# Rescheduling of the last tile's MLP steps and clock-warming matmuls on a three-slot PSUM ring

A Trainium2 kernel in raw Bass, reviewed for correctness before it was run.

## The reference

~~~python
import numpy as np
import jax
import jax.numpy as jnp
def _softmax(x, axis=-1):
    return jax.nn.softmax(x, axis=axis)
def _gelu(x):
    return jax.nn.gelu(x, approximate=True)
def _silu(x):
    return jax.nn.silu(x)
def _sigmoid(x):
    return jax.nn.sigmoid(x)
def _layernorm(x, axis=-1, eps=1e-05):
    m = jnp.mean(x, axis=axis, keepdims=True)
    v = jnp.var(x, axis=axis, keepdims=True)
    return (x - m) / jnp.sqrt(v + eps)
def _scatter_add(tgt, idx, src, axis=0):
    return tgt.at[idx].add(src)
def _segment_sum(src, seg, n):
    return jax.ops.segment_sum(src, seg, n)
kernel_name = 'mk_dlrm_tower_d1_rec_r8_315771'
def setup_inputs(seed: int=0):
    np.random.seed(seed)
    _w = jnp.asarray
    def _rec_inputs():
        import jax
        import jax.numpy as jnp
        _tk = jax.random.key(seed)
        ids = jnp.stack([jax.random.randint(jax.random.fold_in(_tk, 200 + f), (512,), 0, v, jnp.int32) for f, v in enumerate([12500, 1250, 125000, 12500, 12500, 1250, 1000, 1000, 12500, 1000, 12500, 1250, 12500, 1250, 1000, 12500, 1000, 1000, 1000, 1250, 1250, 12500, 1250, 1250, 1250, 1250])], axis=1)
        tbl_0 = 0.05 * jax.random.normal(jax.random.fold_in(_tk, 500 + 0), (12500, 128), jnp.float32)
        tbl_1 = 0.05 * jax.random.normal(jax.random.fold_in(_tk, 500 + 1), (1250, 128), jnp.float32)
        tbl_2 = 0.05 * jax.random.normal(jax.random.fold_in(_tk, 500 + 2), (125000, 128), jnp.float32)
        tbl_3 = 0.05 * jax.random.normal(jax.random.fold_in(_tk, 500 + 3), (12500, 128), jnp.float32)
        tbl_4 = 0.05 * jax.random.normal(jax.random.fold_in(_tk, 500 + 4), (12500, 128), jnp.float32)
        tbl_5 = 0.05 * jax.random.normal(jax.random.fold_in(_tk, 500 + 5), (1250, 128), jnp.float32)
        tbl_6 = 0.05 * jax.random.normal(jax.random.fold_in(_tk, 500 + 6), (1000, 128), jnp.float32)
        tbl_7 = 0.05 * jax.random.normal(jax.random.fold_in(_tk, 500 + 7), (1000, 128), jnp.float32)
        tbl_8 = 0.05 * jax.random.normal(jax.random.fold_in(_tk, 500 + 8), (12500, 128), jnp.float32)
        tbl_9 = 0.05 * jax.random.normal(jax.random.fold_in(_tk, 500 + 9), (1000, 128), jnp.float32)
        tbl_10 = 0.05 * jax.random.normal(jax.random.fold_in(_tk, 500 + 10), (12500, 128), jnp.float32)
        tbl_11 = 0.05 * jax.random.normal(jax.random.fold_in(_tk, 500 + 11), (1250, 128), jnp.float32)
        tbl_12 = 0.05 * jax.random.normal(jax.random.fold_in(_tk, 500 + 12), (12500, 128), jnp.float32)
        tbl_13 = 0.05 * jax.random.normal(jax.random.fold_in(_tk, 500 + 13), (1250, 128), jnp.float32)
        tbl_14 = 0.05 * jax.random.normal(jax.random.fold_in(_tk, 500 + 14), (1000, 128), jnp.float32)
        tbl_15 = 0.05 * jax.random.normal(jax.random.fold_in(_tk, 500 + 15), (12500, 128), jnp.float32)
        tbl_16 = 0.05 * jax.random.normal(jax.random.fold_in(_tk, 500 + 16), (1000, 128), jnp.float32)
        tbl_17 = 0.05 * jax.random.normal(jax.random.fold_in(_tk, 500 + 17), (1000, 128), jnp.float32)
        tbl_18 = 0.05 * jax.random.normal(jax.random.fold_in(_tk, 500 + 18), (1000, 128), jnp.float32)
        tbl_19 = 0.05 * jax.random.normal(jax.random.fold_in(_tk, 500 + 19), (1250, 128), jnp.float32)
        tbl_20 = 0.05 * jax.random.normal(jax.random.fold_in(_tk, 500 + 20), (1250, 128), jnp.float32)
        tbl_21 = 0.05 * jax.random.normal(jax.random.fold_in(_tk, 500 + 21), (12500, 128), jnp.float32)
        tbl_22 = 0.05 * jax.random.normal(jax.random.fold_in(_tk, 500 + 22), (1250, 128), jnp.float32)
        tbl_23 = 0.05 * jax.random.normal(jax.random.fold_in(_tk, 500 + 23), (1250, 128), jnp.float32)
        tbl_24 = 0.05 * jax.random.normal(jax.random.fold_in(_tk, 500 + 24), (1250, 128), jnp.float32)
        tbl_25 = 0.05 * jax.random.normal(jax.random.fold_in(_tk, 500 + 25), (1250, 128), jnp.float32)
        _rk = jax.random.fold_in(_tk, 7)
        r_dense_features = 7.22013e-05 + 1.00017 * jax.random.normal(jax.random.fold_in(_rk, 101), (512, 128), jnp.float32)
        W_top1 = 0.0456912 * jax.random.normal(jax.random.fold_in(_tk, 801), (479, 512), jnp.float32)
        W_top2 = 0.0441942 * jax.random.normal(jax.random.fold_in(_tk, 802), (512, 256), jnp.float32)
        W_top3 = 0.0625 * jax.random.normal(jax.random.fold_in(_tk, 803), (256, 1), jnp.float32)
        b_top1 = jnp.zeros((512,), jnp.float32)
        b_top2 = jnp.zeros((256,), jnp.float32)
        return (r_dense_features, ids, tbl_0, tbl_1, tbl_2, tbl_3, tbl_4, tbl_5, tbl_6, tbl_7, tbl_8, tbl_9, tbl_10, tbl_11, tbl_12, tbl_13, tbl_14, tbl_15, tbl_16, tbl_17, tbl_18, tbl_19, tbl_20, tbl_21, tbl_22, tbl_23, tbl_24, tbl_25, W_top1, b_top1, W_top2, b_top2, W_top3)
    r_dense_features, ids, tbl_0, tbl_1, tbl_2, tbl_3, tbl_4, tbl_5, tbl_6, tbl_7, tbl_8, tbl_9, tbl_10, tbl_11, tbl_12, tbl_13, tbl_14, tbl_15, tbl_16, tbl_17, tbl_18, tbl_19, tbl_20, tbl_21, tbl_22, tbl_23, tbl_24, tbl_25, W_top1, b_top1, W_top2, b_top2, W_top3 = _rec_inputs()
    def _L0_rec_setup():
        import jax, jax.numpy as jnp
        import numpy as np
        FEATURE_NUM = 27
        key = jax.random.key(seed)
        k1, k2 = jax.random.split(key)
        B, N, D = (8192, FEATURE_NUM - 1, 128)
        dense_features = jax.random.normal(k1, (B, D), dtype=jnp.float32)
        sparse_features = jax.random.normal(k2, (B, N, D), dtype=jnp.float32)
        return {'dense_features': dense_features, 'sparse_features': sparse_features}
    _L0_rec_all = _L0_rec_setup()
    _L0_rec_in = {k: v for k, v in _L0_rec_all.items() if k in ()}
    del _L0_rec_all
    return {'r_dense_features': r_dense_features, 'ids': ids, 'tbl_0': tbl_0, 'tbl_1': tbl_1, 'tbl_2': tbl_2, 'tbl_3': tbl_3, 'tbl_4': tbl_4, 'tbl_5': tbl_5, 'tbl_6': tbl_6, 'tbl_7': tbl_7, 'tbl_8': tbl_8, 'tbl_9': tbl_9, 'tbl_10': tbl_10, 'tbl_11': tbl_11, 'tbl_12': tbl_12, 'tbl_13': tbl_13, 'tbl_14': tbl_14, 'tbl_15': tbl_15, 'tbl_16': tbl_16, 'tbl_17': tbl_17, 'tbl_18': tbl_18, 'tbl_19': tbl_19, 'tbl_20': tbl_20, 'tbl_21': tbl_21, 'tbl_22': tbl_22, 'tbl_23': tbl_23, 'tbl_24': tbl_24, 'tbl_25': tbl_25, 'W_top1': W_top1, 'b_top1': b_top1, 'W_top2': W_top2, 'b_top2': b_top2, 'W_top3': W_top3}
def reference(r_dense_features, ids, tbl_0, tbl_1, tbl_2, tbl_3, tbl_4, tbl_5, tbl_6, tbl_7, tbl_8, tbl_9, tbl_10, tbl_11, tbl_12, tbl_13, tbl_14, tbl_15, tbl_16, tbl_17, tbl_18, tbl_19, tbl_20, tbl_21, tbl_22, tbl_23, tbl_24, tbl_25, W_top1, b_top1, W_top2, b_top2, W_top3):
    import jax
    import jax.numpy as jnp
    def _L0_rec_ref(dense_features, sparse_features):
        import jax, jax.numpy as jnp
        import numpy as np
        FEATURE_NUM = 27
        combined = jnp.concatenate([dense_features[:, None, :], sparse_features], axis=1)
        interactions = jnp.einsum('bfd,bgd->bfg', combined, combined)
        iu, ju = jnp.triu_indices(FEATURE_NUM, k=1)
        return interactions[:, iu, ju]
    e = jnp.stack([tbl_0[ids[:, 0]], tbl_1[ids[:, 1]], tbl_2[ids[:, 2]], tbl_3[ids[:, 3]], tbl_4[ids[:, 4]], tbl_5[ids[:, 5]], tbl_6[ids[:, 6]], tbl_7[ids[:, 7]], tbl_8[ids[:, 8]], tbl_9[ids[:, 9]], tbl_10[ids[:, 10]], tbl_11[ids[:, 11]], tbl_12[ids[:, 12]], tbl_13[ids[:, 13]], tbl_14[ids[:, 14]], tbl_15[ids[:, 15]], tbl_16[ids[:, 16]], tbl_17[ids[:, 17]], tbl_18[ids[:, 18]], tbl_19[ids[:, 19]], tbl_20[ids[:, 20]], tbl_21[ids[:, 21]], tbl_22[ids[:, 22]], tbl_23[ids[:, 23]], tbl_24[ids[:, 24]], tbl_25[ids[:, 25]]], axis=1)
    z = _L0_rec_ref(r_dense_features, e)
    z = z.reshape(z.shape[0], -1)
    h = jnp.concatenate([z, r_dense_features], axis=1)
    h = jnp.maximum(h @ W_top1 + b_top1, 0.0)
    h = jnp.maximum(h @ W_top2 + b_top2, 0.0)
    y = h @ W_top3
    return y
_drawn_inputs = setup_inputs
def setup_inputs(seed=0):
    import zlib
    import numpy as np
    out = dict(_drawn_inputs(seed))
    spreads = {'b_top1': (0.0, 0.1), 'b_top2': (0.0, 0.1)}
    factors = {}
    for name, (base, spread) in spreads.items():
        noise = np.random.default_rng([zlib.crc32(name.encode()), seed]).standard_normal(out[name].shape)
        drawn = base * np.exp(spread * noise) if base else spread * noise
        out[name] = jnp.asarray(drawn.astype(out[name].dtype))
    for name, factor in factors.items():
        out[name] = (out[name] * factor).astype(out[name].dtype)
    return out
~~~

## The kernel before

This version passed the check below.

~~~python
import concourse.bass as bass
from concourse import mybir
from contextlib import ExitStack
def dlrm_tower(nc, ids, picked_ids, dense, tables, w1_pairs, w1_dense, b1, w2, b2, w3, out):
    fp32 = mybir.dt.float32
    fp32r = mybir.dt.float32r
    int32 = mybir.dt.int32
    ALU = mybir.AluOpType
    ACT = mybir.ActivationFunctionType
    P = 128
    BATCH = out.shape[1]
    TILES = BATCH // P
    D = dense.shape[1]
    NT = len(tables)
    NF = NT + 1
    QUAD = 4
    NS = picked_ids.shape[0]
    TS = TILES - picked_ids.shape[1] // P
    picked_tables = tables[NT - NS:]
    TROWS = 125
    CHUNKS = [tbl.shape[0] // TROWS for tbl in picked_tables]
    KMAX = max(CHUNKS)
    MADE = [n - 1 for n in CHUNKS]
    SLOTS = 12
    LOADS = 3
    PARTS = 3
    SHIFTS = NF // 2
    PITCH = NF + SHIFTS
    KI = 9
    KP = NF // KI
    H1, H2 = w1_dense.shape[1], w2.shape[1]
    M1, M2 = H1 // P, H2 // P
    BLK = 32
    QUADRANTS = P // BLK
    def quads(t):
        n = NF if t < TS else NF - NS
        return [range(f, min(f + QUAD, n)) for f in range(0, n, QUAD)]
    STEPS = {
        (0, "start"): [("select", 0)],
        (0, 1): [("select", 1)],
        (0, 2): [("select", 2)],
        (0, 3): [("select", 3)],
        (0, 4): [("select", 4)],
        (0, 5): [("select", 5)],
        (0, 6): [("select", 6)],
        (0, "gram"): [("select", 7), ("pairs", 0), ("dense", 0)],
        (1, 0): [("layer1", 0), ("select", 8)],
        (1, 4): [("layer2", 0)],
        (2, 0): [("layer3", 0)],
        (2, 1): [("pairs", 1), ("dense", 1)],
        (2, 2): [("layer1", 1)],
        (2, 4): [("layer2", 1)],
        (3, 0): [("layer3", 1)],
        (3, 1): [("pairs", 2), ("dense", 2), ("layer1", 2)],
        (3, 3): [("layer2", 2), ("layer3", 2), ("dense", 3)],
        (3, "gram"): [("warm", 9), ("pairs", 3), ("layer1", 3), ("layer2", 3), ("layer3", 3)],
    }
    def steps_after(t, q):
        return STEPS.get((t, q), [])
    RING = 3
    turn = {}
    for t, q in [(0, "start")] + [(t, q) for t in range(TILES) for q in [*range(len(quads(t))), "mid", "gram"]]:
        if q in range(len(quads(t))):
            turn["quad", t, q] = len(turn)
        for step in steps_after(t, q):
            if step[0] in ("select", "layer3"):
                turn[step] = len(turn)
    ctx = ExitStack()
    with ctx:
        def sb(name, shape, dt=fp32):
            return ctx.enter_context(nc.sbuf_tensor(name, shape, dt))
        def ps(name, shape):
            return ctx.enter_context(nc.psum_tensor(name, shape, fp32))
        def sem(name):
            return ctx.enter_context(nc.semaphore(name))
        ids_sb = sb("ids_sb", [P, TILES, NT], mybir.dt.int32)
        dense_sb = sb("dense_sb", [P, TILES, D])
        emb = [sb(f"emb{t}", [P, quads(t)[-1][-1], D]) for t in range(TILES)]
        identity = sb("identity", [P, P])
        feat_t = sb("feat_t", [P, TILES, P * NF + BLK - NF])
        feat_v = feat_t[:, :, 0:P * NF].rearrange("p t (b f) -> p t b f", f=NF)
        pairs = sb("pairs", [P, BLK * PITCH])
        packed = sb("packed", [P, 2, NF * SHIFTS])
        pairs_t = sb("pairs_t", [KI * SHIFTS, KP, P])
        h1_t = sb("h1_t", [P, M1, P])
        h2_t = sb("h2_t", [P, TILES, M2, P])
        ids_all = sb("ids_all", [P, LOADS, (TILES - TS) * P], int32)
        row_int = [sb(f"row_int{k}", [TROWS, k], int32) for k in sorted(set(CHUNKS))]
        row_of = {k: sb(f"row_of{k}", [TROWS, k]) for k in sorted(set(CHUNKS))}
        table_raw = sb("table_raw", [TROWS, LOADS, KMAX * D])
        table_hi = sb("table_hi", [TROWS, PARTS, KMAX * D], fp32r)
        table_lo = sb("table_lo", [TROWS, PARTS, KMAX * D], fp32r)
        distance = sb("distance", [TROWS, 2, (TILES - TS) * P])
        last_hot = sb("last_hot", [TROWS, 2, (TILES - TS) * P], fp32r)
        one_hot = sb("one_hot", [TROWS, SLOTS, (TILES - TS) * P], fp32r)
        y_row = sb("y_row", [1, BATCH])
        w1p_sb = sb("w1p_sb", [KI * SHIFTS, KP, H1])
        w1d_sb = sb("w1d_sb", [P, H1])
        w2_sb = sb("w2_sb", [P, M1, H2])
        w3_sb = sb("w3_sb", [P, M2])
        b1_sb = sb("b1_sb", [P, M1])
        b2_sb = sb("b2_sb", [P, M2])
        ring = [ps(f"ring{i}", [P, QUAD, P]) for i in range(RING)]
        gram_ps = ps("gram_ps", [P, BLK, BLK])
        pairs_t_ps = ps("pairs_t_ps", [P, QUAD, P])
        mlp_ps = [ps(f"mlp_ps{i}", [P, QUAD, P]) for i in range(2)]
        h1_ps = [mlp_ps[m % 2][:, m // 2, :] for m in range(M1)]
        h2_ps = [mlp_ps[0][:, M1 // 2, :], pairs_t_ps[:, KP, :]]
        ids_in = sem("ids_in")
        dense_in = sem("dense_in")
        weights_in = sem("weights_in")
        identity_zero = sem("identity_zero")
        identity_ready = sem("identity_ready")
        tail_zero = sem("tail_zero")
        gathered = [[sem(f"gathered_{t}_{q}") for q in range(len(quads(t)))] for t in range(TILES)]
        ring_filled = sem("ring_filled")
        ring_copied = sem("ring_copied")
        rows_numbered = sem("rows_numbered")
        row_of_ready = sem("row_of_ready")
        ids_all_in = [sem(f"ids_all_in{i}") for i in range(LOADS)]
        table_in = [sem(f"table_in{i}") for i in range(LOADS)]
        hi_ready = sem("hi_ready")
        lo_ready = sem("lo_ready")
        one_hot_ready = sem("one_hot_ready")
        one_hot_used = sem("one_hot_used")
        ids_all_used = sem("ids_all_used")
        distance_ready = sem("distance_ready")
        last_hot_ready = sem("last_hot_ready")
        gram_ready = sem("gram_ready")
        pairs_ready = sem("pairs_ready")
        packed_ready = sem("packed_ready")
        pairs_transposed = sem("pairs_transposed")
        pairs_t_ready = sem("pairs_t_ready")
        h1_summed = sem("h1_summed")
        h1_ready = [sem("h1_ready_dve"), sem("h1_ready_act")]
        h2_summed = sem("h2_summed")
        h2_ready = [sem("h2_ready_dve"), sem("h2_ready_act")]
        y_out = sem("y_out")
        block = ctx.enter_context(nc.Block())
        @block.sync
        def _(sp):
            sp.dma_start(ids_sb[:], ids).then_inc(ids_in, 16)
            def load_table(s):
                if s >= LOADS:
                    sp.wait_ge(ids_all_used, s - LOADS + 1)
                    sp.wait_ge(last_hot_ready, s - LOADS + 1)
                sp.dma_start(ids_all[:, s % LOADS, :],
                             picked_ids[s:s + 1, :].to_broadcast([P, picked_ids.shape[1]])).then_inc(
                                 ids_all_in[s % LOADS], 16)
                n = CHUNKS[s]
                rows = picked_tables[s].rearrange("(p k) d -> p (k d)", k=n)
                for a, b in ((0, 112), (112, TROWS)):
                    sp.dma_start(table_raw[a:b, s % LOADS, 0:n * D], rows[a:b, :]).then_inc(
                        table_in[s % LOADS], 16)
            load_table(0)
            sp.dma_start(dense_sb[:], dense.rearrange("(t p) d -> p t d", p=P)).then_inc(dense_in, 16)
            for s in range(1, NS):
                load_table(s)
                if s == LOADS + 2:
                    for dst, src in ((w1p_sb[:], w1_pairs), (w1d_sb[:], w1_dense),
                                     (w2_sb[:], w2.rearrange("(k p) n -> p k n", p=P)),
                                     (b1_sb[:], b1), (b2_sb[:], b2), (w3_sb[:], w3)):
                        sp.dma_start(dst, src).then_inc(weights_in, 16)
            sp.wait_ge(ring_copied, len(turn))
            sp.dma_start(out, y_row[:]).then_inc(y_out, 16)
            sp.wait_ge(y_out, 16)
        @block.gpsimd
        def _(pool):
            nc.gpsimd.memset(feat_t[:, :, P * NF:], 0.0).then_inc(tail_zero, 1)
            nc.gpsimd.memset(identity[:], 0.0).then_inc(identity_zero, 1)
            for rows in row_int:
                nc.gpsimd.iota(rows[:], pattern=[[1, rows.shape[1]]], base=0,
                               channel_multiplier=rows.shape[1]).then_inc(rows_numbered, 1)
            pool.wait_ge(identity_zero, 1)
            nc.gpsimd.affine_select(out=identity[:], in_=identity[:], compare_op=ALU.not_equal, fill=1.0,
                                    base=0, pattern=[[-1, P]], channel_multiplier=1).then_inc(identity_ready, 1)
            pool.wait_ge(ids_in, 16)
            for t in range(TILES):
                for q, features in enumerate(quads(t)):
                    for f in features:
                        if f > 0:
                            pool.indirect_dma_start(
                                emb[t][:, f - 1, :], None, tables[f - 1],
                                bass.IndirectOffsetOnAxis(ap=ids_sb[:, t, f - 1:f], axis=0),
                            ).then_inc(gathered[t][q], 16)
        @block.vector
        def _(dve):
            def make_one_hot(s):
                n, before = CHUNKS[s], sum(MADE[:s])
                dve.wait_ge(ids_all_in[s % LOADS], 16 * (s // LOADS + 1))
                for k in range(MADE[s]):
                    if k == (n - 2 if s == 0 else 2):
                        dve.wait_ge(hi_ready, s + 1)
                        nc.vector.tensor_tensor(table_lo[:, s % PARTS, 0:n * D], table_raw[:, s % LOADS, 0:n * D],
                                                table_hi[:, s % PARTS, 0:n * D].bitcast(fp32),
                                                ALU.subtract).then_inc(lo_ready, 1)
                    c = before + k
                    if c >= SLOTS:
                        dve.wait_ge(one_hot_used, c - SLOTS + 1)
                    last = nc.vector.tensor_scalar(one_hot[:, c % SLOTS, :], ids_all[0:TROWS, s % LOADS, :],
                                                   row_of[n][:, k:k + 1], None, ALU.is_equal)
                    last.then_inc(one_hot_ready, 1)
                dve.wait_ge(one_hot_ready, before + MADE[s])
                dve.wait_ge(lo_ready, s + 1)
                dve.sem_inc(ids_all_used, 1)
            def layer1(t):
                if t == 0:
                    dve.wait_ge(weights_in, 96)
                dve.wait_ge(h1_summed, 2 * t + 1)
                for m in range(0, M1, 2):
                    nc.vector.tensor_scalar(h1_t[:, m, :], h1_ps[m], b1_sb[:, m:m + 1], 0.0,
                                            ALU.add, ALU.max).then_inc(h1_ready[0], 1)
            def layer2(t):
                dve.wait_ge(h2_summed, M2 * t + 1)
                nc.vector.tensor_scalar(h2_t[:, t, 0, :], h2_ps[0], b2_sb[:, 0:1], 0.0,
                                        ALU.add, ALU.max).then_inc(h2_ready[0], 1)
            def take_steps(t, q):
                for step, i in steps_after(t, q):
                    if step == "select" and i + 1 < NS:
                        make_one_hot(i + 1)
                    if step == "layer1":
                        layer1(i)
                    if step == "layer2":
                        layer2(i)
            dve.wait_ge(rows_numbered, len(row_int))
            for rows in row_int:
                last = nc.vector.tensor_copy(row_of[rows.shape[1]][:], rows[:])
                last.then_inc(row_of_ready, 1)
            dve.wait_ge(row_of_ready, len(row_int))
            make_one_hot(0)
            take_steps(0, "start")
            for t in range(TILES):
                for q in range(len(quads(t))):
                    take_steps(t, q)
                take_steps(t, "mid")
                dve.wait_ge(gram_ready, t + 1)
                if t >= 1:
                    dve.wait_ge(packed_ready, t)
                by_j = gram_ps[:].rearrange("p g j -> p j g")
                to_j = pairs[:].rearrange("p (i j) -> p j i", j=PITCH)
                nc.vector.transpose(to_j[:, 1:NF, :], by_j[:, 1:NF, :])
                nc.vector.transpose(to_j[:, NF:PITCH, :], by_j[:, 0:SHIFTS, :]).then_inc(pairs_ready, 1)
                dve.wait_ge(pairs_ready, t + 1)
                if t >= 2:
                    dve.wait_ge(pairs_transposed, t - 1)
                rows = pairs[:, 1:1 + NF * (PITCH + 1)].rearrange("p (i s) -> p i s", i=NF)
                nc.vector.tensor_copy(packed[:, t % 2, :].rearrange("p (i s) -> p i s", i=NF),
                                      rows[:, :, 0:SHIFTS]).then_inc(packed_ready, 1)
                take_steps(t, "gram")
        @block.scalar
        def _(act):
            def round_table(s):
                act.wait_ge(table_in[s % LOADS], 32 * (s // LOADS + 1))
                if s >= PARTS:
                    act.wait_ge(ring_filled, turn["select", s - PARTS] + 1)
                nc.scalar.copy(table_hi[:, s % PARTS, 0:CHUNKS[s] * D],
                               table_raw[:, s % LOADS, 0:CHUNKS[s] * D]).then_inc(hi_ready, 1)
            def make_last_hot(s):
                k = CHUNKS[s] - 1
                act.wait_ge(ids_all_in[s % LOADS], 16 * (s // LOADS + 1))
                if s >= 2:
                    act.wait_ge(last_hot_ready, s - 1)
                nc.scalar.activation(distance[:, s % 2, :], ids_all[0:TROWS, s % LOADS, :], ACT.Square,
                                     bias=row_of[CHUNKS[s]][:, k:k + 1], scale=-1.0).then_inc(distance_ready, 1)
                act.wait_ge(distance_ready, s + 1)
                nc.scalar.activation(last_hot[:, s % 2, :], distance[:, s % 2, :], ACT.Relu,
                                     bias=1.0, scale=-1.0).then_inc(last_hot_ready, 1)
            def copy_selected(s):
                n = turn["select", s]
                act.wait_ge(ring_filled, n + 1)
                nc.scalar.copy(feat_v[:, TS:TILES, :, NF - NS + s],
                               ring[n % RING][:, 0:TILES - TS, :]).then_inc(ring_copied, 1)
            def copy_pairs(t):
                act.wait_ge(pairs_transposed, t + 1)
                nc.scalar.copy(pairs_t[:], pairs_t_ps[0:KI * SHIFTS, 0:KP, :]).then_inc(pairs_t_ready, 1)
            def layer1(t):
                if t == 0:
                    act.wait_ge(weights_in, 96)
                act.wait_ge(h1_summed, 2 * t + 2)
                for m in range(1, M1, 2):
                    nc.scalar.activation(h1_t[:, m, :], h1_ps[m], ACT.Relu,
                                         bias=b1_sb[:, m:m + 1]).then_inc(h1_ready[1], 1)
            def layer2(t):
                act.wait_ge(h2_summed, M2 * t + 2)
                nc.scalar.activation(h2_t[:, t, 1, :], h2_ps[1], ACT.Relu,
                                     bias=b2_sb[:, 1:2]).then_inc(h2_ready[1], 1)
            def layer3(t):
                n = turn["layer3", t]
                act.wait_ge(ring_filled, n + 1)
                nc.scalar.copy(y_row[:, t * P:(t + 1) * P], ring[n % RING][0:1, 0, :]).then_inc(ring_copied, 1)
            def take_steps(t, q):
                for step, i in steps_after(t, q):
                    if step == "select":
                        if i + 1 < NS:
                            make_last_hot(i + 1)
                        copy_selected(i)
                        if i + PARTS < NS:
                            round_table(i + PARTS)
                    if step == "pairs":
                        copy_pairs(i)
                    if step == "layer1":
                        layer1(i)
                    if step == "layer2":
                        layer2(i)
                    if step == "layer3":
                        layer3(i)
            act.wait_ge(row_of_ready, len(row_int))
            make_last_hot(0)
            for s in range(min(PARTS, NS)):
                round_table(s)
            take_steps(0, "start")
            for t in range(TILES):
                for q, features in enumerate(quads(t)):
                    n = turn["quad", t, q]
                    act.wait_ge(ring_filled, n + 1)
                    nc.scalar.copy(feat_v[:, t, :, features[0]:features[-1] + 1].rearrange("p b f -> p f b"),
                                   ring[n % RING][:, 0:len(features), :]).then_inc(ring_copied, 1)
                    take_steps(t, q)
                take_steps(t, "mid")
                take_steps(t, "gram")
        @block.tensor
        def _(pe):
            def ring_free(n):
                if n >= RING:
                    pe.wait_ge(ring_copied, n - RING + 1)
            def select(s):
                n, before = turn["select", s], sum(MADE[:s])
                ring_free(n)
                for k in range(CHUNKS[s]):
                    c = before + k
                    if k < MADE[s]:
                        pe.wait_ge(one_hot_ready, c + 1)
                        rows = one_hot[:, c % SLOTS, :]
                    else:
                        pe.wait_ge(last_hot_ready, s + 1)
                        rows = last_hot[:, s % 2, :]
                    if k == 0:
                        pe.wait_ge(hi_ready, s + 1)
                        pe.wait_ge(lo_ready, s + 1)
                    for part in (table_hi, table_lo):
                        last = nc.tensor.matmul(ring[n % RING][:, 0:TILES - TS, :],
                                                part[:, s % PARTS, k * D:(k + 1) * D], rows,
                                                start=(k == 0 and part is table_hi),
                                                stop=(k == CHUNKS[s] - 1 and part is table_lo))
                    last.then_inc(one_hot_used if k < MADE[s] else ring_filled, 1)
            def layer1_sum(m, weights, inputs, first=False, last=False):
                return nc.tensor.matmul(h1_ps[m], weights[:, m * P:(m + 1) * P], inputs,
                                        start=first and m < 2, stop=last, skip_group_check=True)
            BY_BANK = [*range(0, M1, 2), *range(1, M1, 2)]
            def transpose_pairs(t):
                pe.wait_ge(packed_ready, t + 1)
                if t >= 1:
                    pe.wait_ge(h2_ready[1], t)
                for k in range(KP):
                    last = nc.tensor.transpose(pairs_t_ps[0:KI * SHIFTS, k, :],
                                               packed[:, t % 2, KI * SHIFTS * k:KI * SHIFTS * (k + 1)],
                                               identity[:])
                last.then_inc(pairs_transposed, 1)
            def dense_part(t):
                if t == 0:
                    pe.wait_ge(weights_in, 96)
                for m in BY_BANK:
                    if t >= 1 and m < 2:
                        pe.wait_ge([h2_ready[0], h1_ready[1]][m], [t, (M1 // 2) * t][m])
                    layer1_sum(m, w1d_sb, feat_v[:, t, :, 0], first=True)
            def layer1(t):
                pe.wait_ge(pairs_t_ready, t + 1)
                for m in BY_BANK:
                    for k in range(KP):
                        last = layer1_sum(m, w1p_sb[:, k, :], pairs_t[:, k, :], last=(k == KP - 1))
                    if m >= M1 - 2:
                        last.then_inc(h1_summed, 1)
            def layer2(t):
                for half in range(2):
                    for m in range(M2):
                        for k in range(half, M1, 2):
                            if m == 0:
                                pe.wait_ge(h1_ready[half], (M1 // 2) * t + k // 2 + 1)
                            if m == 0 and k == 0:
                                pe.wait_ge(h1_ready[0], (M1 // 2) * (t + 1))
                            last = nc.tensor.matmul(h2_ps[m], w2_sb[:, k, m * P:(m + 1) * P], h1_t[:, k, :],
                                                    start=(k == 0), stop=(k == M1 - 1))
                        if half == 1:
                            last.then_inc(h2_summed, 1)
            def layer3(t):
                n = turn["layer3", t]
                ring_free(n)
                for k in range(M2):
                    pe.wait_ge(h2_ready[k], t + 1)
                    last = nc.tensor.matmul(ring[n % RING][0:1, 0, :], w3_sb[:, k:k + 1], h2_t[:, t, k, :],
                                            start=(k == 0), stop=(k == M2 - 1))
                last.then_inc(ring_filled, 1)
            def warm(count):
                n = turn["layer3", TILES - 2]
                ring_free(n)
                for _ in range(count):
                    nc.tensor.matmul(ring[n % RING][:, 0, :], identity[:], identity[:], start=True, stop=True)
            def take_steps(t, q):
                for step, i in steps_after(t, q):
                    {"select": select, "pairs": transpose_pairs, "dense": dense_part, "layer1": layer1,
                     "layer2": layer2, "layer3": layer3, "warm": warm}[step](i)
            take_steps(0, "start")
            pe.wait_ge(identity_ready, 1)
            pe.wait_ge(dense_in, 16)
            pe.wait_ge(tail_zero, 1)
            for t in range(TILES):
                for q, features in enumerate(quads(t)):
                    n = turn["quad", t, q]
                    pe.wait_ge(gathered[t][q], 16 * sum(1 for f in features if f > 0))
                    ring_free(n)
                    for k, f in enumerate(features):
                        rows = emb[t][:, f - 1, :] if f > 0 else dense_sb[:, t, :]
                        last = nc.tensor.transpose(ring[n % RING][:, k, :], rows, identity[:])
                    last.then_inc(ring_filled, 1)
                    take_steps(t, q)
                gathered_last = turn["quad", t, len(quads(t)) - 1]
                pe.wait_ge(ring_copied, 1 + (gathered_last if t < TS else max(gathered_last, turn.get(("select", NS - 1), 0))))
                if t >= 1:
                    pe.wait_ge(pairs_ready, t)
                for g in range(BLK):
                    if g == BLK // 2:
                        take_steps(t, "mid")
                    for c in range(QUADRANTS):
                        at = (BLK * c + g) * NF
                        last = nc.tensor.matmul(gram_ps[BLK * c:BLK * (c + 1), g, 0:NF],
                                                feat_t[:, t, at:at + BLK], feat_t[:, t, at:at + NF],
                                                start=True, stop=True)
                last.then_inc(gram_ready, 1)
                take_steps(t, "gram")
_TABLES = 26
_FEATURES = _TABLES + 1
_P = 128
_SELECTED = (6, 7, 9, 14, 16, 17, 18, 1, 5)
_SELECTED_FROM = 1
_ORDER = tuple(f for f in range(_TABLES) if f not in _SELECTED) + _SELECTED
def _pair_rows():
    import numpy as _np
    row = {}
    for a in range(_FEATURES):
        for b in range(a + 1, _FEATURES):
            row[a, b] = len(row)
    feature = (0,) + tuple(f + 1 for f in _ORDER)
    rows = []
    for i in range(_FEATURES):
        for s in range(1, _FEATURES // 2 + 1):
            rows.append(row[tuple(sorted((feature[i], feature[(i + s) % _FEATURES])))])
    return _np.array(rows)
def kernel(**inputs):
    import numpy as _np
    import concourse.bacc as _bacc
    from concourse import mybir as _mybir
    from concourse.bass_utils import run_bass_kernel_spmd as _run
    ids = _np.asarray(inputs["ids"])[:, list(_ORDER)]
    w1 = _np.asarray(inputs["W_top1"])
    batch = ids.shape[0]
    rows = _pair_rows()
    laid_out = {
        "ids": ids.reshape(batch // _P, _P, _TABLES).transpose(1, 0, 2),
        "picked_ids": ids[_SELECTED_FROM * _P:, _TABLES - len(_SELECTED):].T,
        "dense": _np.asarray(inputs["r_dense_features"]),
        "w1_pairs": w1[rows].reshape(3, len(rows) // 3, -1).transpose(1, 0, 2),
        "w1_dense": w1[len(rows):],
        "b1": _np.asarray(inputs["b_top1"]).reshape(-1, _P).T,
        "w2": _np.asarray(inputs["W_top2"]),
        "b2": _np.asarray(inputs["b_top2"]).reshape(-1, _P).T,
        "w3": _np.asarray(inputs["W_top3"]).reshape(-1, _P).T,
    }
    for f in range(_TABLES):
        laid_out[f"tbl_{f}"] = _np.asarray(inputs[f"tbl_{f}"])
    nc = _bacc.Bacc("TRN2", target_bir_lowering=False, num_devices=1)
    arrays, aps = {}, {}
    for name, a in laid_out.items():
        a = _np.ascontiguousarray(a)
        arrays[f"in_{name}_dram"] = a
        aps[name] = nc.dram_tensor(f"in_{name}_dram", a.shape, _mybir.dt.from_np(a.dtype),
                                   kind="ExternalInput").ap()
    out = nc.dram_tensor("out_dram", (1, batch), _mybir.dt.float32, kind="ExternalOutput").ap()
    dlrm_tower(nc, aps["ids"], aps["picked_ids"], aps["dense"], [aps[f"tbl_{f}"] for f in _ORDER],
               aps["w1_pairs"], aps["w1_dense"], aps["b1"], aps["w2"], aps["b2"], aps["w3"], out)
    r = _run(nc, [arrays], core_ids=[0])
    return r.results[0]["out_dram"].reshape(batch, 1)
~~~

## The change

The change reschedules work in the last batch tile so that TensorE has fewer waits and stays warm. Layer 2 of tile 2 moves one quad earlier, and its layer 3 moves behind the tile-3 gram matmuls, where its inputs are long finished. The block of nine identity matmuls is replaced by two, with three before the tile-3 dense part and seven in the gap while VectorE transposes and packs the last gram. The ring turns are recomputed from the same `STEPS` table, so every engine follows the new order.

~~~diff
--- before.py
+++ after.py
@@ -51,10 +51,11 @@
         (2, 2): [("layer1", 1)],
         (2, 4): [("layer2", 1)],
         (3, 0): [("layer3", 1)],
         (3, 1): [("pairs", 2), ("dense", 2), ("layer1", 2)],
-        (3, 3): [("layer2", 2), ("layer3", 2), ("dense", 3)],
-        (3, "gram"): [("warm", 9), ("pairs", 3), ("layer1", 3), ("layer2", 3), ("layer3", 3)],
+        (3, 2): [("layer2", 2)],
+        (3, 3): [("warm", 3), ("dense", 3)],
+        (3, "gram"): [("layer3", 2), ("warm", 7), ("pairs", 3), ("layer1", 3), ("layer2", 3), ("layer3", 3)],
     }
     def steps_after(t, q):
         return STEPS.get((t, q), [])
     RING = 3
~~~

## The check

The check is the build for the chip, then a run in the instruction-level simulator with its race detector on. The run must end, and the outputs must be finite and agree with the reference within bounds. The ways it can end:

A. it passes
B. a data race: two accesses to the same memory (SBUF, PSUM or DRAM) that nothing orders, a PSUM bank conflict among them
C. a semaphore race: a wait that different increments can meet, or an increment or clear that is not ordered with a wait and can change what the wait sees
D. deadlock or hang: instructions wait on each other for ever, whether the build finds the cycle, the simulator stops, or the run times out
E. NaN or inf turns up in an output or on the way
F. wrong values: finite, but they differ from the reference by more than the check allows
G. a read of memory that was never written or still holds another tile's data, or an access out of bounds
H. the build refuses the kernel: no space, an operand or instruction that the hardware rules do not allow, or a check of the builder such as low-precision accumulation
I. the chip stops the program with an error

## The review, before the run

**Ring turns.** `TS` is 1. Tile 0 has 7 quads and tiles 1 to 3 have 5 each. Walking `STEPS` in order gives tile 3 these turns: quad 0 = 27, layer3(1) = 28, quad 1 = 29, quad 2 = 30, quad 3 = 31, quad 4 = 32, layer3(2) = 33, layer3(3) = 34. The total stays 35. PE fills and ACT copies in the same order, so `ring_filled` and `ring_copied` counts match, and SP's final `wait_ge(ring_copied, len(turn))` is reachable.

**warm(3) after quad 3.** `n = turn["layer3", TILES - 2]` is 33, so it writes `ring[0]`. `ring_free(33)` waits for `ring_copied >= 31`, meaning turns 0 to 30 are copied. The previous occupant of `ring[0]` is turn 30, so the slot is free. Turns 31 and 32 use `ring[1]` and `ring[2]`. Safe.

**layer3(2) after the gram.** It writes `ring[0][0:1, 0, :]` as turn 33. It waits for `h2_ready[k] >= 3` and then raises `ring_filled` to 34. ACT waits for `ring_filled >= 34` and copies `ring[n % RING][0:1, 0, :]` into `y_row`. Only that copy raises `ring_copied` to 34. Safe by itself.

**warm(7) directly after layer3(2).** This place deserves the least trust. It again takes n = 33, the turn layer3(2) has just filled, and targets `ring[0][:, 0, :]`, which includes partition 0.
- Its guard is still `ring_copied >= 31`. That is already met, because the wait before the gram was `1 + gathered_last` = 33.
- Nothing makes PE wait for `ring_copied >= 34`. The next PE waits, `packed_ready` and `h2_ready[1]` in `transpose_pairs(3)`, come after the warm matmuls and concern other data.
- The identity matmuls are therefore unordered with ACT's read of the same bytes in the same bank. The PSUM page of the Trainium skill says such overlap of TensorE and ScalarE on one bank and quadrant is a collision.
- If the matmul landed first, `y_row` for batch row 256 onward would receive identity row 0, that is 1, 0, 0, and so on.

In the old order layer3(2) was turn 32 and quad 4 was turn 33. The pre-gram wait for `ring_copied >= 34` therefore proved the layer3(2) copy finished before `("warm", 9)` reused its slot. Moving layer3(2) behind that wait removes the only ordering.

**layer2(2) after quad 2.** PE waits on `h1_ready[0]` for both of DVE's reads of `mlp_ps[0]` before writing `h2_ps[0]`. `h2_ps[1]` shares `pairs_t_ps`; ACT's `copy_pairs(2)` finished before layer1(2) began. DVE reads `h2_ps[0]` while PE writes the other bank. Safe.

**dense(3).** m = 0 waits for `h2_ready[0] >= 3`, and DVE reaches layer2(2) at (3, 2). m = 1 waits for `h1_ready[1] >= 6`. The start flags on m < 2 clear banks whose contents were already consumed. Safe.

**pairs(3).** `h2_ready[1] >= 3` protects `pairs_t_ps[:, 3, :]`. Safe.

**layer3(3).** Turn 34 uses `ring[1]`; its guard is `ring_copied >= 32`, which covers turn 31. Safe.

**Deadlock.** ACT does copy 30 before its layer2(2), so warm(3)'s wait is met. ACT's wait on layer3(2) follows copy 32, which PE has already filled. No cycle.

**Semaphore counts.** No semaphore is cleared, and each is raised by one engine's instructions as before.

**Shapes, dtypes, unwritten memory.** All operands and tiles are unchanged; `identity` was ready long before. Numerics are untouched apart from the overwrite.

The race detector should report PE's write against ACT's read in `ring[0]` before any output comparison.

A: 3%, B: 91%, C: 1%, D: 1%, E: 0%, F: 3%, G: 0%, H: 1%, I: 0%.

Forecast: B.

## The result

The version failed with a data race.

~~~text
PsumBankConflict: PSUM bank conflict (core 0): Activation READ(ring0) and the earlier PE WRITE(ring0) both use PSUM bank 0, partitions 0-31, and nothing orders them: the earlier instruction is PE instruction #846 and engine Activation is only synchronized with PE instructions through #839. Two engines may not access one 2048-byte PSUM bank within the same 32-partition quadrant at the same time, reads included and whether or not their bytes overlap (here partitions 0-127 on PE and 0-0 on Activation): the bank is one single-ported RAM per partition and the hardware does not arbitrate. On trn2 the NEFF runs to completion and NRT reports TRAINIUM_NC_ERROR_TYPE_PSUM_COLLISION (NRT_EXEC_COMPLETED_WITH_ERR, code 1004), a colliding read can return corrupted data and a colliding Activation or DVE write is mostly dropped; measured for every pairing of a PE write, an Activation read or write and a DVE read or write in one block, clean across quadrants and across banks. Order the two with a semaphore wait, or put them on different banks. (neuron-cc's scheduler fences such pairs, in a pass concourse does not run; Tile serializes the accesses to each PSUM bank.)
Prior Instruction I-1783 :  PE Matmult out=[dt.float32@ring0_set:[[512, 128], [1, 128]]] in=[dt.float32@identity_set:[[128, 128], [1, 128]], dt.float32@identity_set:[[128, 128], [1, 128]]] start_tensor_calc=True stop_tensor_calc=True tile_size=(128, 128) tile_position=(0, 0) 
Current Instruction I-731 : ACT TensorCopy wait:S[ring_filled]>=34 out=[dt.float32@y_row_set+256:[[512, 1], [1, 128]]] in=[dt.float32@ring0_set:[[512, 1], [1, 128]]]  update:S[ring_copied]++1
~~~

## The repair

A later version passed the same check. Against the failing version:

~~~diff
--- before.py
+++ after.py
@@ -51,10 +51,10 @@
         (2, 2): [("layer1", 1)],
         (2, 4): [("layer2", 1)],
         (3, 0): [("layer3", 1)],
-        (3, 1): [("pairs", 2), ("dense", 2), ("layer1", 2)],
-        (3, 2): [("layer2", 2)],
-        (3, 3): [("warm", 3), ("dense", 3)],
-        (3, "gram"): [("layer3", 2), ("warm", 7), ("pairs", 3), ("layer1", 3), ("layer2", 3), ("layer3", 3)],
+        (3, 1): [("pairs", 2), ("dense", 2)],
+        (3, 2): [("layer1", 2)],
+        (3, 3): [("layer2", 2), ("dense", 3)],
+        (3, "gram"): [("warm", 9), ("pairs", 3), ("layer3", 2), ("layer1", 3), ("layer2", 3), ("layer3", 3)],
     }
     def steps_after(t, q):
         return STEPS.get((t, q), [])
~~~

## Why

**The fault.** In the failing schedule, `(3, "gram")` starts with `("layer3", 2), ("warm", 7)`. Both steps use the same ring turn. `layer3(2)` takes `turn["layer3", 2]`, and `warm` takes `turn["layer3", TILES - 2]`, which with four tiles is the same entry.

Counting the turns gives 21 for tiles 0 and 1 (0 to 20) and six for tile 2 (21 to 26). In tile 3, quad 0 is 27, `layer3(1)` is 28, and quads 1 to 4 are 29 to 32. `layer3(2)` is therefore 33, and 33 % 3 puts it in `ring[0]`.

**The order of events.**
- PE finishes `layer3(2)` and raises `ring_filled` to 34.
- ACT's `layer3(2)` is released by `ring_filled` >= 34. It reads `ring[n % RING][0:1, 0, :]` into `y_row`.
- PE does not wait for that copy. Before the seven matmuls, `warm` calls `ring_free(33)`, which asks only for `ring_copied` >= 31. That covers turn 30, the previous owner of the slot, and not turn 33 itself.
- The wait before the gram, `1 + gathered_last`, had already brought `ring_copied` to 33. `ring_free(33)` therefore holds nothing back.
- The warm matmuls write `ring[n % RING][:, 0, :]` on partitions 0 to 127. This covers the row ACT reads.

`ring_free(n)` proves that the previous owner of the slot has been copied, and proves nothing about the copy of turn n itself. `warm` borrows a turn number without owning it, and here it runs after the owner.

**The message.** It matches. ACT's copy waits on `ring_filled]>=34` and writes `y_row_set+256`, which is 2 × 128, so it is tile 2. The PE write has identity as both operands, so it is a warm matmul. ACT is synchronized through PE #839 and the conflict is with #846. The difference of seven fits the seven warm matmuls, if waits are not numbered separately, which the message does not show.

**Why the old version was safe.** There `layer3(2)` was turn 32 and the last quad was turn 33. The wait before the gram was `ring_copied` >= 34, which included the copy of turn 32. `("warm", 9)` ran after that wait. Its own `ring_free(32)`, which asks for 30, would not have been enough.

**The repair.** The line that removes the fault is `(3, "gram")`, now `("warm", 9), ("pairs", 3), ("layer3", 2), ...`. `layer3(2)` is still turn 33 in `ring[0]`, but the warm matmuls come before it.
- The slot is free for them, because the wait before the gram has proved copies 0 to 32.
- `layer3(2)` then overwrites the row that ACT will read, from the same engine, with `start=(k == 0)`.
- The increment that meets ACT's wait on `ring_filled` >= 34 comes after the warm matmuls in PE order.
- No later step writes `ring[0]`: `layer3(3)` is turn 34 and uses `ring[1]`.

This cures the race, since it adds a real order and leaves the check as it was.

**Lines that have nothing to do with it.** Moving `("layer1", 2)` to `(3, 2)` and `("layer2", 2)` back to `(3, 3)` does not touch the ring turns. Removing `("warm", 3)` after quad 3 is not needed either. By count it waited for copies 0 to 30, and the last owner of `ring[0]` was turn 30.

A smaller change to the failing version would be to put `("warm", 7)` before `("layer3", 2)` on that one line (not run).

**Not settled.** The parts of the repair were not run separately. The run stopped at the conflict, so it does not show what values `y_row` would have received.

## On a chip

It can do harm on a chip as well: the PSUM page of the Trainium skill records a TensorE write against a ScalarE read in one bank and quadrant at the same time as a `PSUM_COLLISION`, where the run ends with status 1004 and the read can return wrong data. The code shows a second harm, since a warm matmul that lands before the copy puts identity row 0 in place of tile 2's results. Whether the two overlap in a given run on a chip was not shown.

## The review in hindsight

The review named the cause and chose the right letter. The deciding step was to compute the turn that `warm` borrows and compare its guard with the copy that matters: "Its guard is still `ring_copied >= 31`", followed by "Nothing makes PE wait for `ring_copied >= 34`".

It also explained why the earlier order had passed: the wait before the gram, and not `ring_free`, had covered the copy of `layer3(2)`. That comparison showed that moving one step removed an ordering that no line near `warm` states.

Its separate clearing of `("warm", 3)` agrees with the count, since turn 30 is the previous owner of `ring[0]`. The message bears out the engines, the buffer, the semaphore value and the `y_row` offset of 256. No real flaw was found.

## What to carry to other kernels

When a step is moved in a schedule with a shared buffer ring, recount the turn numbers and, for each writer, work out which copy its wait really proves. A guard that asks for the previous owner of a slot does not protect the current owner's result from a filler or warming write that reuses the same turn number. Check whether such a write comes after the previous owner's copy and before the owner on the same engine, or else waits for the owner's copy. On PSUM, give TensorE writes and ScalarE reads of one bank and quadrant an explicit order.
